# A change to a kernel

A Trainium2 kernel in Tile. Each change is traced through the code before it is run; then its result is given, and at the end why.

## The inputs

From the reference program:

~~~python
kernel_name = 'mk_pixart_seq_d1_seqx_r2_67aa4b'
~~~

The reference program's inputs, by name, type and shape:

~~~text
x: float32 [16, 1024, 512]
ctx_1024: float32 [16, 64, 512]
cond_1024: float32 [16, 512]
L0_xcond_Wq: float32 [512, 512]
L0_xcond_bq: float32 [512]
L0_xcond_Wkv: float32 [512, 1024]
L0_xcond_bkv: float32 [1024]
L0_xcond_Wp: float32 [512, 512]
L0_xcond_bp: float32 [512]
L0_xcond_Wss_q: float32 [512, 1024]
L0_xcond_bss_q: float32 [1024]
L0_xcond_Wss_kv: float32 [512, 1024]
L0_xcond_bss_kv: float32 [1024]
~~~

## The kernel

This version passes the check below. Parts that the changes do not touch are left out, as marked.

~~~python
import math
from contextlib import ExitStack
import concourse.bass as bass
import concourse.tile as tile
from concourse import mybir
from concourse._compat import with_exitstack
from concourse.masks import make_identity
F32 = mybir.dt.float32
AF = mybir.ActivationFunctionType
ALU = mybir.AluOpType
AX = mybir.AxisListType
PSUM = bass.MemoryType.PSUM
# ... lines 13 to 32 left out
):
# ... lines 34 to 39 left out
    HPC = P // DH
    TB = 512
    NT = TB // P
    BPB = LQ // TB
    NB = B * BPB
# ... lines 45 to 52 left out
    big = ctx.enter_context(tc.tile_pool(name="big", bufs=1))
# ... lines 54 to 96 left out
    def load_residual(i):
        tag = "r" if i < NB - 1 else "x"
# ... lines 99 to 121 left out
        at = 0
# ... lines 123 to 131 left out
        at = j * H + m * half
# ... lines 133 to 147 left out
    def load_projection(again=False):
        src = w_p.rearrange("(c p) o -> p c o", p=P)
        if again:
# ... lines 151 to 472 left out
        w, at = w_p_sb if v == 7 else w_q_sb, HO + k % 2 * P
# ... lines 474 to 484 left out
    def feature_quarters(i, v, eng=nc.gpsimd):
        tt, x, t = eng.tensor_tensor, feature_quarter(i, v), t_quarters
        tt(t[:, 0:2], x[:, 1, 0:2, :], x[:, 0:2, 0, :], ALU.subtract)
        tt(t[:, 2], x[:, 1, 1, :], t[:, 0], ALU.subtract)
        tt(t[:, 3], x[:, 0, 1, :], t[:, 2], ALU.subtract)
# ... lines 490 to 548 left out
    for g, at in GROUPS.items():
# ... lines 550 to 606 left out
    def paired(i):
        return i < NB - 2
    s_tiles, m_tiles = {}, {}
    s_banks = {}
    def score_products(i, z):
# ... lines 612 to 625 left out
        if i < NB - 1:
# ... lines 627 to 639 left out
    def copied(i, z, e):
        nc.scalar.copy(s_tiles[i, z][:, 2 * e : 2 * e + 2, :], s_banks[i, z][e])
    def scores(i, z, crossed=False):
        score_products(i, z)
        maximum(i, z, 0)
        copied(i, z, 1 if crossed else 0)
        maximum(i, z, 1)
        copied(i, z, 0 if crossed else 1)
# ... lines 648 to 658 left out
    def maxima(i):
        m = small.tile([P, HPC * NJ], F32, tag="m", name=f"m_{i}", bufs=2)
        both(m, m_tiles.pop(i), ALU.max)
        mb_tiles[i] = spread(i, m, f"mb_{i}", other=i == NB - 1)
# ... lines 663 to 665 left out
    def lowered(i, e):
        rs = slice(2 * e, 2 * e + 2)
        nc.vector.tensor_tensor(
            s_tiles[i, 1][:, rs, :], s_banks[i, 1][e], mb_tiles[i][:, rs, :], ALU.subtract
        )
    def subtract_half(i, z, e):
        rs = slice(2 * e, 2 * e + 2)
        s = s_tiles[i, z][:, rs, :]
        nc.gpsimd.tensor_tensor(s, s, mb_tiles[i][:, rs, :], ALU.subtract)
    l_tiles = {}
    raw_tiles = {}
    def weights(i, z):
        s = p = s_tiles[i, z]
        if z == 1 and paired(i):
            raw_tiles[i] = s
            p = s_tiles[i, z] = big.tile([P, HPC, TB], F32, tag="big3", name=f"p_{i}")
        nc.scalar.activation(p, s, AF.Exp, scale=SCALE)
    def swapped(i):
        for g in range(2):
            at = 64 * g
            nc.sync.dma_start(s_tiles[i, 1][at : at + 32], s_tiles[i, 0][at + 32 : at + 64])
    def exchanged(i, k):
        s0, s1 = s_tiles[i, 0], s_tiles[i, 1]
        if k == 0:
            raw_tiles[i] = big.tile([P, HPC, TB], F32, tag="big3", name=f"p_{i}")
        t = raw_tiles[i]
        for g in range(2):
            lo, hi = slice(64 * g, 64 * g + 32), slice(64 * g + 32, 64 * g + 64)
            dst, src = ((t[lo], s0[hi]), (t[hi], s1[hi]), (s0[hi], s1[lo]))[k]
            nc.sync.dma_start(dst, src)
        if k == 2:
            s_tiles[i, 1] = raw_tiles.pop(i)
    def weights_whole(i, z):
        nc.scalar.activation(s_tiles[i, z], s_tiles[i, z], AF.Exp, scale=SCALE)
    def again(i, g):
        at = 64 * g
        nc.scalar.activation(
            s_tiles[i, 0][at + 32 : at + 64], raw_tiles[i][at : at + 32], AF.Exp, scale=SCALE
        )
        if g == 1:
            raw_tiles.pop(i)
# ... lines 707 to 717 left out
    def inverse(i):
# ... lines 719 to 721 left out
        vb_tiles[i] = spread(i, v, f"vb_{i}", other=i == NB - 1)
# ... lines 723 to 727 left out
    def total(i):
        if 0 < i < NB - 2:
# ... lines 730 to 747 left out
    def inverse_rows(i):
        lt = lt_tiles.pop(i)
        nc.vector.reciprocal(lt, lt)
        v = small.tile([P, NC, NJ], F32, tag="vr", name=f"vr_{i}", bufs=1)
        d = dram.tile([NC, 32, HPC, NJ], F32, tag="lt", name=f"ltd_{i}")
        nc.sync.dma_start(d.rearrange("c a r j -> (c a) r j"), lt)
        for r in range(HPC):
            nc.sync.dma_start(v[32 * r : 32 * r + 32], d[:, :, r, :].rearrange("c a j -> a c j"))
        vt_rows[i] = v
    def reciprocal_rows(i):
        lt = lt_tiles.pop(i)
        v = small.tile([P, 2, 32], F32, tag="vr", name=f"vr_{i}", bufs=1)
        d = dram.tile([2, P, 32], F32, tag="lt", name=f"ltd_{i}")
        flat = lt.rearrange("p r j -> p (r j)")
        nc.vector.reciprocal(flat, flat)
        nc.vector.transpose(v.rearrange("p k a -> p (k a)"), flat)
        nc.sync.dma_start(d.rearrange("k x a -> x k a"), v)
        vt_rows[i] = d
    def read_rows(i, rs=range(HPC)):
        if rs[0] == 0:
            vb_tiles[i] = qpool.tile([P, NC, TB], F32, tag="vb", name=f"vb_{i}", bufs=1)
        for r in rs:
            src = vt_rows[i][r // 2].rearrange("(c k j) a -> k c (j a)", c=NC, k=2)
            src = src[r % 2 : r % 2 + 1].to_broadcast([32, NC, TB])
            nc.sync.dma_start(vb_tiles[i][32 * r : 32 * r + 32], src)
        if rs[-1] == HPC - 1:
            vt_rows.pop(i)
    def spread_rows(i, cs=range(NC)):
        n = len(cs)
        v = vt_rows[i][:, cs[0] : cs[-1] + 1, :].rearrange("p c j -> p (c j)")
        if cs[0] == 0:
            vb_tiles[i] = qpool.tile([P, NC, TB], F32, tag="vb", name=f"vb_{i}", bufs=1)
        nc.vector.transpose(
            vb_tiles[i][:, cs[0] : cs[-1] + 1, :].rearrange("p c q -> p (c q)"),
            v.unsqueeze(2).to_broadcast([P, n * NJ, 32]),
        )
        if cs[-1] == NC - 1:
            vt_rows.pop(i)
    def divided(i, es=None):
# ... lines 787 to 790 left out
        if es[0] == 0:
            pool, tag = (big, "big2") if i == NB - 2 else (opool, "ot")
# ... lines 793 to 837 left out
    def mixed(i, es=(0, 1)):
        if es[0] == 0:
            if i == NB - 2:
# ... lines 841 to 882 left out
    def acc_bank(i, n):
        if i == NB - 1 and n == 2:
            return 4
        return (2 if n in (1, 6, 5, 3) else 3) - (2 if i in (NB - 3, NB - 1) else 0)
    z_halves = []
    def biased(i, k):
        b = b_first if k == 2 else b_diff
        if i == NB - 1 and k == 2:
            pair = ps_s.tile([P, 2, TB], F32, tag="s", name=f"pp_{i}_0b")
            z_halves.append(bank(f"pp_{i}_0", 0))
            z_halves.append(pair[:, 0, :])
            acc[4] = pair[:, 1, :]
            for h in z_halves:
                nc.scalar.copy(h[:, :HO], b)
            return
        k = acc_bank(i, 1 if k == 2 else 7)
        acc[k] = bank(f"pp_{i}_{k}", k)
        b = b.unsqueeze(1).to_broadcast([P, 2, HO])
        nc.scalar.copy(acc[k].rearrange("p (t h) -> p t h", t=2), b)
# ... lines 902 to 925 left out
    def product(i, n):
        rows, cols = {
            1: (lambda: half_rows(i, 0, 0), lambda: half_weights(0, 0)),
            2: (lambda: half_rows(i, 0, 1), lambda: half_weights(1, 0)),
            3: (lambda: half_rows(i, 1, 1), lambda: wt[0][:, 3]),
            4: (lambda: half_rows(i, 0, 1), lambda: half_weights(1, 1)),
            5: (lambda: s1_tiles[i], lambda: wt[0][:, 0]),
            6: (lambda: s2_tiles[i], lambda: wt[0][:, 1]),
            7: (lambda: half_rows(i, 1, 0), lambda: wt[0][:, 2]),
        }[n]
        rows, cols = rows(), cols()
        k = acc_bank(i, n)
        if n == 2 and (i, 2) not in seeded and k < 4:
            acc[k] = bank(f"pp_{i}_{n}", k)
        for t in range(2):
            for c in range(HC):
                if i == NB - 1 and n in (1, 6, 5, 3):
                    to = z_halves[t][:, :HO]
                else:
                    to = acc[k][:, t * HO : (t + 1) * HO]
                nc.tensor.matmul(
                    to,
                    lhsT=rows[:, c, t * P : (t + 1) * P],
                    rhs=cols[:, c, :],
                    start=n == 2 and (i, 2) not in seeded and t == 0 and c == 0,
                    stop=c == HC - 1,
                    skip_group_check=True,
                )
# ... lines 954 to 967 left out
    def inner_weight_sums(v):
        w = lambda m, c: inner_weight(v, m, c)
        s = lambda k: inner_sum(v, k)
        tt = nc.gpsimd.tensor_tensor
        if v == 7:
            seventh_sums.append(const.tile([P, P], F32, tag="ident", name="seventh_sums"))
        tt(s(0), w(1, 0), w(1, 1), ALU.add)
        tt(s(1), s(0), w(0, 0), ALU.subtract)
        tt(s(2), w(0, 0), w(1, 0), ALU.subtract)
        tt(s(3), w(0, 1), s(1), ALU.subtract)
        if v == 1:
            b = const.tile([P, HO], F32, tag="first", name="first_bias")
            nc.gpsimd.tensor_copy(b[:, :P], b_first[:, :P])
            tt(b[:, P:], b_first[:, P:], b_first[:, :P], ALU.subtract)
            inner_bias[v] = b
        else:
            tt(b_diff[:, P:], b_diff[:, P:], b_diff[:, :P], ALU.subtract)
            inner_bias[v] = b_diff
    def inner_biased(i, v):
        k = acc_bank(i, v)
        acc[k] = bank(f"pp_{i}_{k}", k)
        nc.scalar.copy(acc[k][:, :HO], inner_bias[v])
        nc.scalar.copy(acc[k][:, HO:], zero.to_broadcast([P, HO]))
# ... lines 991 to 994 left out
    def inner_quarters(i, v, eng=nc.gpsimd):
        if v == 1:
            t = opool.tile([P, 4, P], F32, tag="s2", name=f"first_{i}")
        else:
            t = rpool.tile([P, HPC * TB], F32, tag="spread", name=f"seventh_{i}")
            t = t[:, : 4 * P].rearrange("p (k n) -> p k n", k=4)
        inner_tiles[i, v] = t
        x, tt = inner_rows(i, v), eng.tensor_tensor
        tt(t[:, 0:2], x[:, 1, 0:2, :], x[:, 0:2, 0, :], ALU.subtract)
        tt(t[:, 2], x[:, 1, 1, :], t[:, 0], ALU.subtract)
        tt(t[:, 3], x[:, 0, 1, :], t[:, 2], ALU.subtract)
    def inner_products(i, v, first):
        w = lambda m, c: inner_weight(v, m, c)
        s = lambda k: inner_sum(v, k)
        t, x = inner_tiles[i, v], inner_rows(i, v)
        if first:
            todo = (
                (0, w(0, 0), x[:, 0, 0, :]),
                (2, s(0), t[:, 0]),
                (1, s(2), t[:, 1]),
                (3, s(1), t[:, 2]),
            )
        else:
            todo = (
                (0, w(0, 1), x[:, 0, 1, :]),
                (2, s(3), x[:, 1, 1, :]),
                (1, w(1, 1), t[:, 3]),
            )
        for q, rhs, lhsT in todo:
            nc.tensor.matmul(
                acc[acc_bank(i, v)][:, q * P : (q + 1) * P],
                lhsT=lhsT,
                rhs=rhs,
                start=False,
                stop=True,
                skip_group_check=True,
            )
    def inner_copies(i, v):
        a = acc[acc_bank(i, v)].rearrange("p (k e n) -> p k e n", k=2, e=2)
        nc.scalar.copy(inner_tiles[i, v][:, 0:2], a[:, :, 0, :])
    def inner_adds(i, v):
        a, t, tt = acc[acc_bank(i, v)], inner_tiles[i, v], nc.vector.tensor_tensor
        both_ = a[:, P : 3 * P].rearrange("p (k n) -> p k n", k=2)
        tt(t[:, 2], a[:, 3 * P :], t[:, 0], ALU.add)
        tt(both_, both_, t[:, 2:3].to_broadcast([P, 2, P]), ALU.add)
        tt(a[:, 3 * P :], a[:, P : 2 * P], t[:, 1], ALU.add)
    def added(i, n):
# ... lines 1042 to 1044 left out
        if i < NB - 1 or n not in (1, 6, 5, 3):
            a = acc[k].rearrange("p (t h) -> p t h", t=2)
        if i == NB - 1:
# ... lines 1048 to 1258 left out
    copied(0, 0, 1)
# ... lines 1260 to 1263 left out
    copied(0, 0, 0)
# ... lines 1265 to 1282 left out
    copied(0, 1, 0)
# ... lines 1284 to 1296 left out
    copied(0, 1, 1)
# ... lines 1298 to 1313 left out
    weights(0, 0)
# ... lines 1315 to 1318 left out
    weights(0, 1)
# ... lines 1320 to 1340 left out
    swapped(0)
# ... lines 1342 to 1347 left out
    copied(1, 0, 1)
    copied(1, 0, 0)
    maximum(1, 0, 1)
    context_product('B', 'v', 6)
    again(0, 0)
# ... lines 1353 to 1355 left out
    inverse_rows(0)
# ... lines 1357 to 1364 left out
    again(0, 1)
# ... lines 1366 to 1368 left out
    copied(1, 1, 1)
    context_out('B', 'v', 5)
    copied(1, 1, 0)
# ... lines 1372 to 1397 left out
    weights(1, 0)
    query_product(2, 7)
    spread_rows(0)
# ... lines 1401 to 1408 left out
    query_product(2, 3)
    feature_sums(3, nc.gpsimd, (0,))
    turn(4, (1,))
    row_sums(0, 0)
    weights(1, 1)
    total(1)
    swapped(1)
    biased(0, 2)
    query_added(2, 4)
    feature_sums(3, nc.gpsimd, (1,))
    query_out(2, 3)
    q_stats(5, (3,))
    hidden(4, (3,))
    q_scale(5)
    turn(4, (2,))
    product(0, 1)
    added(0, 1)
    score_products(2, 0)
    copied(2, 0, 0)
    feature_sums(3, nc.gpsimd, (2,))
    maximum(2, 0, 1)
    copied(2, 0, 1)
    hidden(5, (2,))
    product(0, 2)
    query_product(3, 1)
    query_seed(3)
    maximum(2, 0, 0)
    score_products(2, 1)
    query_product(3, 6)
    turn(4, (3,))
    load_x(6)
    row_total(1)
    added(0, 2)
    query_product(3, 2)
    move(4, ks=(0,))
    again(1, 0)
    inverse_rows(1)
    weight_sums()
    move(4, ks=(1,))
    move(4, ks=(2,))
    biased(0, 3)
    maximum(2, 1, 1)
    maximum(2, 1, 0)
    maxima(2)
    product(0, 7)
    move(4, ks=(3,))
    row_sums(0, 1)
    product(0, 6)
    again(1, 1)
    hidden(5, (0,))
    subtract(2, zs=(0,))
    added(0, 7)
    product(0, 4)
    hidden(5, (1,))
    added(0, 6)
    q_stats(6, (0,))
    query_out(3, 2)
    query_out(3, 6)
    product(0, 5)
    q_stats(6, (1,))
    q_stats(6, (2,))
    q_stats(6, (3,))
    added(0, 5)
    feature_sums(3, nc.gpsimd, (3,))
    spread_rows(1)
    copied(2, 1, 1)
    copied(2, 1, 0)
    mix(1)
    product(0, 3)
    added(0, 4)
    subtract(2, zs=(1,))
    weights(2, 0)
    added(0, 3)
    divided(1)
    row_sums(1, 0)
    turn(5, (0,))
    turn(5, (1,))
    turn(5, (2,))
    hidden(5, (3,))
    query_product(3, 7)
# ... lines 1489 to 1495 stand in the diff
    scale_features(4, (2,))
    turn(5, (3,))
    load_x(7)
    added(1, 1)
    scale_features(4, (0,))
    scale_features(4, (1,))
    scale_features(4, (3,))
    product(1, 2)
    total(2)
# ... lines 1505 to 1513 stand in the diff
    row_total(2)
    move(5, ks=(0,))
    row_sums(1, 1)
    query_out(3, 3)
    feature_sums(4, nc.gpsimd, (1,))
    q_scale(6)
    feature_sums(4, nc.gpsimd, (2,))
    weight_quarter_sums(7)
# ... lines 1522 to 1532 stand in the diff
    for i in range(3, NB - 2):
        a, b, n, f = (i - 1, i - 2, i + 1, i + 2)
        score_products(i, 0)
        maximum(i, 0, 0)
        quarter_products(n, 1, True)
        product(b, 6)
        copied(i, 0, 1)
        maximum(i, 0, 1)
        quarter_copies(n, 1)
        copied(i, 0, 0)
        score_products(i, 1)
        quarter_adds(n, 1)
# ... lines 1545 to 1560 stand in the diff
        subtract(i, zs=(0,))
        if i + 4 < NB:
            q_stats_two(i + 4, (0,))
        if i + 4 < NB:
            q_stats_two(i + 4, (1,))
        quarter_copies(n, 7)
        added(b, 5)
        product(b, 4)
# ... lines 1569 to 1574 stand in the diff
        if i < NB - 3:
            hidden(i + 3, (1,))
        added(b, 3)
        mix(a)
        if i < NB - 3:
            hidden(i + 3, (0,))
        query_product(n, 5)
        if i < NB - 3:
# ... lines 1583 to 1588 stand in the diff
        scale_features(f, (3,))
        if i < NB - 3:
            turn(i + 3, (0,))
        inner_biased(a, 1)
        if i < NB - 3:
            turn(i + 3, (1,))
        inner_products(a, 1, True)
        inner_copies(a, 1)
# ... lines 1597 to 1603 stand in the diff
        output_seed(a)
        product(a, 2)
# ... lines 1606 to 1619 stand in the diff
        if i + 3 < NB:
            move(i + 3, ks=(1,))
        row_sum(a, 2)
        if i + 4 < NB:
            q_stats(i + 4, (2,))
        scale_features(f, (2,))
        if i + 3 < NB:
            move(i + 3, ks=(2,))
        if i + 4 < NB:
            q_stats(i + 4, (3,))
# ... lines 1630 to 1636 stand in the diff
        if i + 4 < NB:
            q_square_mean(i + 4, range(2))
        if i + 4 < NB:
# ... lines 1640 to 1660 stand in the diff
    score_products(y, 0)
    maximum(y, 0, 0)
    quarter_products(z, 1, True)
    product(y - 2, 6)
    copied(y, 0, 1)
    maximum(y, 0, 1)
    quarter_copies(z, 1)
    copied(y, 0, 0)
    score_products(y, 1)
    quarter_adds(z, 1)
    quarter_products(z, 1, False)
    added(y - 2, 6)
    feature_quarters(z, 7)
    query_seed(z)
    product(y - 2, 5)
    maximum(y, 1, 1)
    maximum(y, 1, 0)
    maxima(y)
    lowered(y, 0)
    lowered(y, 1)
    query_product(z, 2)
    query_out(z, 2)
    query_product(z, 6)
    added(y - 2, 7)
    quarter_products(z, 7, True)
    query_out(z, 6)
    subtract(y, zs=(0,))
    quarter_copies(z, 7)
    added(y - 2, 5)
    product(y - 2, 4)
    product(y - 2, 3)
    quarter_adds(z, 7)
    quarter_products(z, 7, False)
    added(y - 2, 4)
    added(y - 2, 3)
    query_product(z, 5)
    query_out(z, 7)
    weights(y, 0)
    query_product(z, 4)
    weights(y, 1)
    query_added(z, 5)
    total(y)
# ... lines 1703 to 1708 stand in the diff
    inner_quarters(y - 1, 1)
    row_sum(y - 1, 0)
    inner_biased(y - 1, 1)
    score_products(z, 0)
    inner_products(y - 1, 1, True)
    inner_copies(y - 1, 1)
    inner_adds(y - 1, 1)
    maximum(z, 0, 0)
    copied(z, 0, 1)
    copied(z, 0, 0)
    maximum(z, 0, 1)
    inner_products(y - 1, 1, False)
    output_seed(y - 1)
    score_products(z, 1)
    maximum(z, 1, 0)
    maximum(z, 1, 1)
    copied(z, 1, 1)
    maxima(z)
    copied(z, 1, 0)
    product(y - 1, 2)
# ... lines 1729 to 1754 stand in the diff
    added(y - 1, 7)
    added(y - 1, 5)
    row_sum(y, 0)
    weights(z, 1)
    sums(z, 1)
    halves_total(z)
    inverse_rows(z)
    inner_biased(y, 1)
    product(y - 1, 4)
    inner_products(y, 1, True)
    inner_copies(y, 1)
    inner_adds(y, 1)
    product(y - 1, 3)
    added(y - 1, 4)
    inner_products(y, 1, False)
    added(y - 1, 3)
    output_seed(y)
    load_projection(again=True)
    row_sum(y, 1)
    row_sum(y, 2)
    spread_rows(z, (0, 1))
    spread_rows(z, (2, 3))
    mix(z)
    divided(z, (0,))
    divided(z, (1,))
# ... lines 1780 to 1797 stand in the diff
    product(y, 4)
    product(z, 2)
    row_sum(z, 2, nc.vector)
    added(z, 1)
    product(y, 3)
# ... lines 1803 to 1816 stand in the diff
    product(z, 4)
    added(z, 5)
    product(z, 3)
    added(z, 4)
    added(z, 3)
_INS = [
    "x",
    "ctx_1024",
    "cond_1024",
    "L0_xcond_Wq",
    "L0_xcond_bq",
    "L0_xcond_Wkv",
    "L0_xcond_bkv",
    "L0_xcond_Wp",
    "L0_xcond_bp",
    "L0_xcond_Wss_q",
    "L0_xcond_bss_q",
    "L0_xcond_Wss_kv",
    "L0_xcond_bss_kv",
]
_OUTS = [((16, 1024, 512), "float32")]
def kernel(**inputs):
    import numpy as _np
    import concourse.bacc as _bacc
    import concourse.tile as _tile
    from concourse import mybir as _mybir
    from concourse.bass_utils import run_bass_kernel_spmd as _run
    nc = _bacc.Bacc("TRN2", target_bir_lowering=False, num_devices=1)
    arrays, args = {}, []
    for name in _INS:
        a = _np.ascontiguousarray(inputs[name])
        arrays[f"in_{name}_dram"] = a
        args.append(nc.dram_tensor(f"in_{name}_dram", a.shape, _mybir.dt.from_np(a.dtype), kind="ExternalInput").ap())
    for i, (shape, dtype) in enumerate(_OUTS):
        dt = _mybir.dt.from_np(_np.dtype(dtype))
        args.append(nc.dram_tensor(f"out_{i}_dram", shape, dt, kind="ExternalOutput").ap())
    with _tile.TileContext(nc) as tc:
        cross_attention_block(tc, *args)
    r = _run(nc, [arrays], core_ids=[0])
    return r.results[0]["out_0_dram"]
~~~

## The check

Each version is built for the chip and then run in the instruction-level simulator with its race detector on. The run must end, and the outputs must be finite and agree with the reference within bounds. A version can fail by a data race, a semaphore race, a deadlock, NaN or inf, wrong values, a read of memory that it has not written, or a refusal by the build. The simulator fills memory that was never written with NaN and refuses most reads of bytes that still belong to an earlier tile. Tile gives a tile its slot at its first write; tiles of one tag take their slots in the order in which the code first writes them, while other ready work may be reordered; a deadlock over slots is found when the kernel is built.

## Change 1, to the kernel above

~~~diff
--- before.py
+++ after.py
@@ -1489,7 +1489,7 @@
     query_out(3, 7)
     query_product(3, 5)
     query_added(3, 5)
-    weights_whole(2, 1)
+    weights(2, 1)
     query_product(3, 4)
     biased(1, 2)
     product(1, 1)
@@ -1505,9 +1505,7 @@
     feature_quarters(4, 1)
     query_product(3, 3)
     query_added(3, 4)
-    exchanged(2, 0)
-    exchanged(2, 1)
-    exchanged(2, 2)
+    swapped(2)
     added(1, 2)
     feature_sums(4, nc.gpsimd, (0,))
     biased(1, 3)
@@ -1522,11 +1520,8 @@
     inner_weight_sums(1)
     move(5, ks=(1,))
     product(1, 7)
-    inner_weight_sums(7)
     move(5, ks=(2,))
-    reciprocal_rows(2)
-    read_rows(2, (0, 1))
-    read_rows(2, (2, 3))
+    inverse_rows(2)
     feature_sums(4, nc.gpsimd, (3,))
     move(5, ks=(3,))
     load_residual(2)
@@ -1545,16 +1540,18 @@
         quarter_products(n, 1, False)
         added(b, 6)
         feature_quarters(n, 7)
+        again(a, 0)
         query_seed(n)
+        again(a, 1)
         product(b, 5)
         maximum(i, 1, 1)
         maximum(i, 1, 0)
         maxima(i)
         lowered(i, 0)
-        lowered(i, 1)
         query_product(n, 2)
         query_out(n, 2)
         query_product(n, 6)
+        copied(i, 1, 1)
         added(b, 7)
         quarter_products(n, 7, True)
         query_out(n, 6)
@@ -1569,6 +1566,7 @@
         product(b, 3)
         quarter_adds(n, 7)
         quarter_products(n, 7, False)
+        spread_rows(a)
         added(b, 4)
         if i < NB - 3:
             hidden(i + 3, (3,))
@@ -1583,6 +1581,7 @@
             hidden(i + 3, (2,))
         divided(a, (0,))
         query_out(n, 7)
+        subtract_half(i, 1, 1)
         divided(a, (1,))
         inner_quarters(a, 1)
         row_sum(a, 0)
@@ -1597,7 +1596,7 @@
         inner_adds(a, 1)
         weights(i, 0)
         query_product(n, 4)
-        weights_whole(i, 1)
+        weights(i, 1)
         if i < NB - 3:
             turn(i + 3, (2,))
         inner_products(a, 1, False)
@@ -1606,14 +1605,11 @@
         if i < NB - 3:
             turn(i + 3, (3,))
         row_sum(a, 1)
-        inner_quarters(a, 7)
         query_added(n, 5)
         total(i)
         if i + 3 < NB and i < NB - 5:
             load_x(i + 5)
-        exchanged(i, 0)
-        exchanged(i, 1)
-        exchanged(i, 2)
+        swapped(i)
         query_product(n, 3)
         if i + 3 < NB:
             move(i + 3, ks=(0,))
@@ -1630,7 +1626,9 @@
         scale_features(f, (0,))
         added(a, 2)
         scale_features(f, (1,))
-        inner_biased(a, 7)
+        if f < NB:
+            feature_quarters(f, 1)
+        biased(a, 3)
         query_added(n, 4)
         feature_sums(f, nc.gpsimd, (0,))
         query_out(n, 3)
@@ -1640,21 +1638,14 @@
             q_scale(i + 4)
         feature_sums(f, nc.gpsimd, (1,))
         row_total(i)
-        reciprocal_rows(i)
-        read_rows(i, (0, 1))
-        read_rows(i, (2, 3))
+        inverse_rows(i)
         if i + 3 < NB:
             move(i + 3, ks=(3,))
         load_residual(i)
         row_sum(a, 3)
         feature_sums(f, nc.gpsimd, (2,))
         feature_sums(f, nc.gpsimd, (3,))
-        inner_products(a, 7, True)
-        inner_copies(a, 7)
-        inner_adds(a, 7)
-        inner_products(a, 7, False)
-        if f < NB:
-            feature_quarters(f, 1)
+        product(a, 7)
         if i == NB - 3:
             load_residual(NB - 1)
     y, z = NB - 2, NB - 1
@@ -1703,6 +1694,9 @@
     query_product(z, 3)
     query_added(z, 4)
     query_out(z, 3)
+    again(y - 1, 0)
+    again(y - 1, 1)
+    spread_rows(y - 1)
     mix(y - 1)
     divided(y - 1, (0,))
     divided(y - 1, (1,))
@@ -1729,26 +1723,21 @@
     row_sum(y - 1, 1)
     row_sum(y - 1, 2)
     row_total(y)
-    reciprocal_rows(y)
-    read_rows(y, (0, 1))
-    read_rows(y, (2, 3))
+    inverse_rows(y)
     load_residual(y)
     subtract(z, zs=(0,))
     subtract(z, zs=(1,))
     added(y - 1, 2)
-    inner_biased(y - 1, 7)
+    biased(y - 1, 3)
     row_sum(y - 1, 3)
     product(y - 1, 6)
-    inner_quarters(y - 1, 7)
-    inner_products(y - 1, 7, True)
-    inner_copies(y - 1, 7)
+    product(y - 1, 7)
     weights(z, 0)
-    inner_adds(y - 1, 7)
     added(y - 1, 6)
     sums(z, 0)
-    inner_products(y - 1, 7, False)
     product(y - 1, 5)
     mix(y)
+    spread_rows(y)
     divided(y, (0,))
     divided(y, (1,))
     inner_quarters(y, 1)
@@ -1780,18 +1769,14 @@
     product(y, 2)
     product(y, 6)
     added(y, 2)
-    inner_biased(y, 7)
+    biased(y, 3)
     row_sum(y, 3)
-    inner_quarters(y, 7)
     added(y, 6)
     product(y, 5)
-    inner_products(y, 7, True)
-    inner_copies(y, 7)
-    inner_adds(y, 7)
+    product(y, 7)
     added(y, 5)
     biased(z, 2)
-    inner_products(y, 7, False)
-    inner_biased(z, 7)
+    biased(z, 3)
     product(z, 1)
     row_sum(z, 0, nc.vector)
     added(y, 7)
@@ -1803,14 +1788,10 @@
     added(y, 4)
     product(z, 6)
     row_sum(z, 1)
-    inner_quarters(z, 7)
     added(y, 3)
-    inner_products(z, 7, True)
-    inner_copies(z, 7)
+    product(z, 7)
     added(z, 6)
     row_sum(z, 3)
-    inner_adds(z, 7)
-    inner_products(z, 7, False)
     added(z, 7)
     product(z, 5)
     added(z, 2)
~~~

### Trace

1. Hunks in diff order.
- 1489: `weights_whole(2, 1)` becomes `weights(2, 1)`, so `p_2` (tag "big3") is first written here and `raw_tiles[2]` is set.
- 1505: three `exchanged(2, k)` become `swapped(2)` (DMA).
- 1522: `inner_weight_sums(7)` goes; `inverse_rows(2)` replaces `reciprocal_rows`/`read_rows` (tags "vr", "lt").
- 1545: `again(a, 0)` and `again(a, 1)` enter; `lowered(i, 1)` becomes `copied(i, 1, 1)`.
- 1569, 1583: `spread_rows(a)` (tag "vb") and `subtract_half(i, 1, 1)` enter.
- 1597, 1606: `weights(i, 1)`, `swapped(i)`; `inner_quarters(a, 7)` goes (tag "spread").
- 1630, 1640: `feature_quarters(f, 1)` moves up; `biased(a, 3)`, `inverse_rows(i)` and `product(a, 7)` enter.
- 1703: `again(y - 1, ...)` and `spread_rows(y - 1)` enter.
- 1729, 1780, 1803: product 7 becomes ordinary for y-1, y and z; `inverse_rows(y)` and `spread_rows(y)` enter.

2. Constants: the output is 16 x 1024 x 512, and TB = 512, so BPB = 2, NB = 32 if B = 16 and LQ = 1024. The loop runs i = 3..29, y = 30, z = 31. `paired(i)` holds for i < 30. A score tile [128, HPC, 512] with HPC = 4 takes 8 KiB per partition.

3. Do the two ways of exchanging halves agree? Old: `t[lo] = s0[hi]`, `t[hi] = s1[hi]`, `s0[hi] = s1[lo]`, all after Exp, and t becomes s1. New: p = Exp(raw); `swapped` puts s0[hi] in p[lo]; `again` puts Exp(raw[lo]) in s0[hi]. p[hi] is Exp(raw[hi]). Both give the same two tiles. `again` writes 32 partitions at 32 or 96 from input at 0 or 64, the form that blocks 0 and 1 use. `total(i)` comes before `swapped(i)` in both places, as for block 1.

4. Does `again` read intact raw scores? `weights` keeps s as `raw_tiles[i]` and writes p in another tile, so raw stays unexponentiated. WAR of `again` on s0[hi] against the DMA of `swapped` is between accesses of one tile, which Tile tracks. Each `again` pair runs once per block: 2 in trip i = 3, 28 in trip i = 29, 29 = y-1 in the tail. No entry is popped twice.

5. Row reciprocals: lt is [128, 4, 16] (64 values per row). Old: `vb[32r.., c, 32j + a] = 1/lt[32c + a, r, j]`. New: d (c, a, r, j) is read to v[32r + a, c, j]; the 32x32 transposes of v repeated 32 times give vb[32r + x, c, 32j + a] = v[32r + a, c, j]. Identical. "vr" is 64 floats per partition in both forms, and d holds 8192 floats in both.

6. Slots of "vr" and "vb", bufs = 1. `spread_rows(1)` precedes `inverse_rows(2)`; in a trip `spread_rows(a)` precedes `inverse_rows(i)`; in the tail `spread_rows(29)` precedes `inverse_rows(30)`, and `spread_rows(30)` precedes `inverse_rows(31)`. Each vb is read by `divided` of its own block before the next `spread_rows`. In code order each slot is freed before its next use.

7. "big3": p_2 follows `mix(1)` and `divided(1)`. In a trip `mix(a)` and `divided(a, ...)` stand before `weights(i, 1)`, so p_{i-1} has been consumed. This closes for i = 3, 16 and 29 alike.

8. Split of the score subtraction: `lowered(i, 0)` handles rows 0:2; `copied(i, 1, 1)` writes rows 2:4 from PSUM on ScalarE; `subtract_half(i, 1, 1)` subtracts on GpSimd with SBUF operands only, before `weights(i, 1)`. All four rows are lowered once. Whether `subtract(i, zs=(0,))` drops `mb_tiles[i]` lies in lines left out; in the tail `subtract(z, zs=(0,))` is followed by `subtract(z, zs=(1,))`, so zs=(0,) keeps the entry there.

9. Could the raw slot jam in the tail? In a trip `again(a, 1)` precedes `lowered(i, 0)`, which first writes s_tiles[i, 1]. In the tail `lowered(y, 0)` stands before `again(y - 1, 0)`. The tags of s_tiles are in left-out lines. If the (29,1) and (30,1) tiles share one slot, `lowered(30, 0)` waits for `again(29, 1)`. Does that depend on `lowered(30)`? It needs raw_29, Exp'd in trip 29, and s0[hi] of block 29 after `swapped(29)` and `total(29)`. It writes an already allocated tile and needs no new slot or PSUM bank. It is ready work and can be placed ahead of the blocked `weights(30, 1)` on ScalarE. The printed dependencies form no cycle; the cost is delay.

10. Product 7: is its bias right? `inner_weight_sums(7)` subtracted within `b_diff` in place. With it removed, `b_diff` stays as blocks 0 and 1 used it in `biased(., 3)`. `inner_weight_sums(1)` writes its bias in the new tile `first_bias`, not in `b_diff`. `biased(i, 3)` takes acc_bank(i, 7): bank 3 for y, bank 1 for 29 and z; the special branch needs k == 2. It comes after `added(., 2)` of the same block, and for z after `added(y - 1, 7)`, the last holder of bank 1.

11. Accumulation: n = 7 issues `start=False`, so bits must be set for adding to the ScalarE seed. The Trainium skill's PSUM page says ScalarE writes leave the bits, and a matmul write sets them. Earlier products in that bank wrote all columns, so the bias is added to. Layout is (t, h), the same that `inner_adds` leaves, since its quarters q sit at q*P.

12. Rows for product 7: `half_rows(i, 1, 0)` must hold the row sum. The old `inner_quarters(., 7)` always stood after `row_sum(., 1)`. Every new `product(., 7)` does too: loop end after `row_sum(a, 3)`; y-1 and y after `row_sum(., 3)`; z directly after `row_sum(z, 1)` and `added(y, 3)`. `wt[0][:, 2]` is the operand blocks 0 and 1 used, and wt[0] also feeds z's later products.

13. `feature_quarters(f, 1)` follows all four `scale_features(f, ...)` and precedes the sums, the same order as `feature_quarters(4, 1)` before the loop. t_quarters' earlier readers, `quarter_products(n, 7, False)`, come earlier in the trip. No reader is overtaken.

14. Weighing: exchange, reciprocals, bias and banks agree with the old arithmetic. The riskiest access is `lowered(30, 0)` waiting on raw_29; `nc.scalar.activation(s_tiles[i, 0][...], raw_tiles[i][...])` depends on nothing after it, so it can run first. A build deadlock over that slot is the remaining chance. The forecast is a pass.

Verdict before the run: it passes the check (chance of passing: 77 in 100).

### Result

The version deadlocked.

~~~text
DeadlockException: Deadlock detected!
Tile s_30_1_9185 (needed by I-9208, InstTensorTensor from kernel.py::668) is waiting for a slot of tag 'big1' of pool 'big' (bufs=1); all of that tag's slots are held by s_29_1_8953.
If the tiles on a line above must be live at the same time, raise bufs= for their tag or give some of them another tag.
  line 1834, in kernel: with _tile.TileContext(nc) as tc:
~~~

## Trying a fix

Step 9 named this slot: `lowered(y, 0)` first writes s_30_1, and s_29_1, held in 'big1' (bufs=1), stays in use until `again(y - 1, 1)`. Its escape is likely closed because `weights(y, 1)`, which needs s_30_1, stands earlier on ScalarE. Both `again` calls can be put before `lowered(y, 0)`, as in a trip.

~~~diff
--- before.py
+++ after.py
@@ -1663,4 +1663,6 @@
     added(y - 2, 6)
     feature_quarters(z, 7)
+    again(y - 1, 0)
+    again(y - 1, 1)
     query_seed(z)
     product(y - 2, 5)
@@ -1695,6 +1697,4 @@
     query_added(z, 4)
     query_out(z, 3)
-    again(y - 1, 0)
-    again(y - 1, 1)
     spread_rows(y - 1)
     mix(y - 1)
~~~

Both readers of s_29_1 now stand before the first write of s_30_1, and they need only `total(29)` and `swapped(29)` from the previous trip, so the slot can be released. No tile or space is added. What remains is a second fault further down the tail that the build had not reached, likely in left-out tags or in the ordinary product 7; its printed operands and banks look consistent. Chance of passing: 82 in 100.

The patched version passed the check.

The run confirms that freeing the raw tile before `lowered(y, 0)` cures the fault for the check; it tested neither the inferred ScalarE link nor a chip. "Both readers of s_29_1" is false: `weights(29, 1)` and `subtract_half(29, 1, 1)` read it too, both within trip 29. "they need only" leaves out the lowered scores and `weights(29, 0)`. Only the late placement of the calls is given up. Any line after `query_seed(z)` and before `lowered(y, 0)` looks possible.

## Why change 1 failed

The deciding rule, that a tag with one slot stays held until its tile's last reader is done, comes from the message and the code. Before the change, `exchanged(i, 2)` made the last read of `s_29_1` within trip 29, so no reader of that tile stood in the tail. The place of the reader behind ScalarE's own blocked work remains an inference, since the message does not name that link.

On a chip. The build stops while the instructions are being ordered, so no program exists and nothing reaches a chip.

The trace in hindsight. Step 9 found the right place and then closed it wrongly. It said of `again` that "It is ready work and can be placed ahead of the blocked `weights(30, 1)` on ScalarE", and step 14 repeated "so it can run first". That took it as given that the scheduler would pick a later instruction to free a slot. Data dependencies and the slots and banks that `again` needs were searched for a cycle; the code order of ScalarE's own instructions was not counted as a possible edge.

The loop showed the warning: it was given its `again` calls ahead of `lowered(i, 0)`, and the tail reversed that order. Step 4 counted the calls once per block but did not compare their position with the next first write. The patched version restores the loop's order.

Step 10 also erred in a detail that did not decide the run: `added(y - 1, 7)` is not the last use of bank 1, since `acc_bank(29, 4)` is 1 as well and `product(y - 1, 4)` comes later, though still before `biased(z, 3)`. Step 9's "raw_29, Exp'd in trip 29" is wrong as well: `weights(29, 1)` only reads the raw tile and writes the result to `p_29`, as step 4 says.

To carry over. When a change keeps a tile of a one-slot tag alive for a later reader, check in the loop and in the unrolled tail that its last reader stands in the code before the tag's next first write. Where it stands later, do not close the case by expecting the scheduler to move that reader ahead of work that depends on the new tile.
